# A change to a kernel

A Trainium2 kernel in raw Bass. Each change is traced through the code before it is run; then its result is given, and at the end why.

## The inputs

From the reference program:

~~~python
kernel_name = 'mk_adaln_attn_ffn_d1_seqx_r2_f6b2fd'
~~~

The reference program's inputs, by name, type and shape:

~~~text
x: float32 [8, 512, 512]
itok_B_0_30: int32 [8]
condB_zX: float32 [8]
condB_zY: float32 [8]
condB_zR: float32 [8]
L0_cond_weights: float32 [32, 512, 512]
L0_attn_time_maa_k: float32 [1, 1, 512]
L0_attn_time_maa_v: float32 [1, 1, 512]
L0_attn_time_maa_r: float32 [1, 1, 512]
L0_attn_time_maa_g: float32 [1, 1, 512]
L0_attn_time_decay: float32 [16, 1]
L0_attn_time_faaaa: float32 [16, 1]
L0_attn_Wr: float32 [512, 512]
L0_attn_Wk: float32 [512, 512]
L0_attn_Wv: float32 [512, 512]
L0_attn_Wg: float32 [512, 512]
L0_attn_Wo: float32 [512, 512]
L0_attn_ln_w: float32 [512]
L0_attn_ln_b: float32 [512]
L0_ffn_Wr: float32 [512, 8]
L0_ffn_br: float32 [8]
L0_ffn_W1: float32 [8, 512, 512]
L0_ffn_b1: float32 [8, 512]
L0_ffn_W2: float32 [8, 512, 512]
L0_ffn_b2: float32 [8, 512]
~~~

## The kernel

This version passes the check below. Parts that the changes do not touch are left out, as marked.

~~~python
from contextlib import ExitStack
import numpy as np
import concourse.bass as bass
from concourse import mybir
F32 = mybir.dt.float32
F32R = mybir.dt.float32r
I32 = mybir.dt.int32
ACT = mybir.ActivationFunctionType
ALU = mybir.AluOpType
AX = mybir.AxisListType
P = 128
B, T, D = 8, 512, 512
KT = D // P
H, N = 16, 32
G = P // N
E = 8
CAP = B * T // E
EW = D + 4
META_GATE, META_TOKEN = D, D + 1
TRASH_ROWS = 2 * CAP
# ... lines 21 to 27 stand in the diff
C_EOFF = C_PRI + E
C_TOK = C_EOFF + E
C_TRASH = C_TOK + KT
CW = C_TRASH + 2 * KT
def shape_constants():
# ... lines 33 to 36 left out
    parts = [p == q, p < q, p // N == q // N, np.maximum(q - p - 1, 0), q > p, q + 0 * p,
             P - 1 - p, one * (E - np.arange(E)), one * (CAP * np.arange(E)), B * T + KT * p + r,
             B * T + KT * p + r + 1, B * T + CAP + KT * p + r + 1]
# ... lines 40 to 42 left out
class Step:
    def __init__(self, reg, off):
        self.reg, self.off = reg, off
    def __sub__(self, k):
        return Step(self.reg, self.off - k)
    def __add__(self, k):
        return Step(self.reg, self.off + k)
    def at(self, per, k):
        return self.reg * per + (self.off * per + k)
    def exists(self):
        return not isinstance(self.reg, int) or 0 <= self.reg + self.off < B
    def index(self):
        return self.reg + self.off
def wait(eng, sem, value):
    if isinstance(value, int) and value <= 0:
        return
    eng.wait_ge(sem, value)
def build(nc, x, subj, zxyr, wcond, maa, wproj, wo, decay_heads, decay_rows, bonus, ln_wb, router_w,
# ... lines 61 to 63 left out
    with ctx:
        def sb(name, shape, dt=F32):
            return ctx.enter_context(nc.sbuf_tensor(name, shape, dt))
        def sb_a(name, shape, dt=F32):
            return attention_memory.enter_context(nc.sbuf_tensor(name, shape, dt))
        def sb_e(name, shape, dt=F32):
            return experts_memory.enter_context(nc.sbuf_tensor(name, shape, dt))
        def sem(name):
            return ctx.enter_context(nc.semaphore(name))
# ... lines 73 to 78 left out
        maa_sb = sb("maa_sb", [P, 4, KT])
# ... lines 80 to 85 left out
        zq = sb("zq", [P, 2, B])
        rw_sb = sb("rw_sb", [P, KT, E])
        rb_sb = sb("rb_sb", [P, E])
        subj_sb = sb("subj_sb", [1, B], I32)
# ... lines 90 to 93 left out
        trash = sb("trash", [P, KT])
        slot_i = sb("slot_i", [P, KT], I32)
        b1_sb = sb("b1_sb", [P, E, KT])
# ... lines 97 to 131 stand in the diff
        ht = sb_e("ht", [P, KT, CAP])
        ht_hi = sb_e("ht_hi", [P, KT, CAP], F32R)
        ht_lo = sb_e("ht_lo", [P, KT, CAP], F32R)
        res = sb_e("res", [P, 2, KT, D])
        b2_sb = sb_e("b2_sb", [P, 2, D])
        experts_memory.close()
        bank = [ctx.enter_context(nc.psum_tensor(f"bank{i}", [P, 512], F32)) for i in range(8)]
        LOW, HIGH = bank[:4], bank[4:]
# ... lines 140 to 145 left out
        s_xw = sem("s_xw")
        s_wp = [sem(f"s_wp{i}") for i in range(5)]
# ... lines 148 to 154 left out
        s_cond = sem("s_cond")
# ... lines 156 to 159 left out
        s_log = sem("s_log")
        s_pre = sem("s_pre")
        s_sc = sem("s_sc")
        s_ktr = sem("s_ktr")
        s_kv = sem("s_kv")
# ... lines 165 to 170 stand in the diff
        s_sq = sem("s_sq")
        s_sd = sem("s_sd")
        s_aff = sem("s_aff")
# ... lines 174 to 180 stand in the diff
        s_nrm = sem("s_nrm")
        s_wv = sem("s_wv")
        s_x1 = sem("s_x1")
# ... lines 184 to 188 left out
        s_rbd = sem("s_rbd")
# ... lines 190 to 208 left out
        block = ctx.enter_context(nc.Block())
        N_ZERO = 16 * (E + 2)
        N_TAB = 2 + 2 * H + 3
        n_cst, n_cst2 = 6 * 16, 5 * 16
        def used_wait(eng, b, p, tt):
            if tt < KT - 1:
# ... lines 215 to 220 stand in the diff
            with eng.Fori(0, B - 3) as i:
                body(Step(i, 2))
            for b in range(B - 1, B + 2):
                body(Step(0, b))
        def load_weights(sp, t, e):
            n = t.index() * 2 + e
            sp.dma_start(w_raw[:, e, 0, :, :],
                         w1[bass.ds(n, 1)].rearrange("a (k p) f -> p (a k) f", p=P)).then_inc(s_we[e], 16)
            sp.dma_start(w_raw[:, e, 1, :, :],
                         w2[bass.ds(n, 1)].rearrange("a (k p) f -> p (a k) f", p=P)).then_inc(s_we[e], 16)
        def load_rows(sp, t, e):
            n = t.index() * 2 + e
            sp.dma_start(rows_sb[:, e, :],
                         slots[bass.ds(n * CAP, CAP)].rearrange("(p r) c -> p (r c)", r=KT)).then_inc(s_ein[e], 16)
            sp.dma_start(b2_sb[:, e, :], b2[bass.ds(n, 1)].to_broadcast([P, D])).then_inc(s_ein[e], 16)
        @block.sync
        def _(sp):
# ... lines 238 to 241 left out
            sp.dma_start(bonus_sb[:], bonus.to_broadcast([P, H])).then_inc(s_cst, 16)
            sp.dma_start(maa_sb[:], maa).then_inc(s_cst, 16)
            sp.dma_start(zs[:], zxyr.to_broadcast([P, 3, B])).then_inc(s_cst, 16)
# ... lines 245 to 254 stand in the diff
            sp.dma_start(rb_sb[:], router_b.to_broadcast([P, E])).then_inc(s_cst2, 16)
            sp.dma_start(b1_sb[:], b1).then_inc(s_cst2, 16)
# ... lines 257 to 265 stand in the diff
                    wait(sp, s_lv, (b - 2).at(4, 4))
                    wait(sp, s_lq, (b - 2).at(4, 4))
                    wait(sp, s_store, (b - 2).at(16, 16))
                    sp.dma_start(x1h[:, 1:KT + 1, :],
                                 x[bass.ds((b - 1).index(), 1)].rearrange("a (p r) t -> (a p) r t", r=KT)
                                 ).then_inc(s_resid, 16)
                    sp.wait_ge(s_x1, (b - 1).at(4, 4))
                    sp.dma_start(out[bass.ds((b - 1).index() * T, T)].rearrange("(p r) t -> p r t", r=KT),
                                 x1h[:, 1:KT + 1, :]).then_inc(s_store, 16)
                    for lo, hi in ((1, 113), (113, P)):
                        sp.dma_start(x1h[lo:hi, 0, :], x1h[lo - 1:hi - 1, KT, :]).then_inc(s_halo, 16)
                    for lo, hi in ((0, 112), (112, P - 1)):
# ... lines 278 to 291 stand in the diff
                        load_weights(sp, Step(0, 0), e)
                body(Step(0, b))
            sp.wait_ge(s_scat, 64 * B + N_ZERO)
            for e in range(2):
                load_rows(sp, Step(0, 0), e)
            with sp.Fori(0, E // 2 - 1) as i:
                for e in range(2):
                    sp.wait_ge(s_wlo, Step(i, 0).at(4, 2 * e + 2))
                    load_weights(sp, Step(i, 1), e)
                for e in range(2):
                    sp.wait_ge(s_etr, Step(i, 0).at(8, 4 * e + 4))
                    sp.wait_ge(s_tok, Step(i, 0).at(8, 4 * e + 4))
                    sp.wait_ge(s_b2, Step(i, 0).at(8, 4 * e + 4))
                    load_rows(sp, Step(i, 1), e)
# ... lines 306 to 334 stand in the diff
                        ins.then_inc(s_used, 1)
            def output_product(b):
                pe.wait_ge(s_wp[4], 16)
                pe.wait_ge(s_z, b.at(4, 4))
                for r in range(KT):
                    nxt = b + 1
                    if nxt.exists():
                        pe.wait_ge(s_pev, nxt.at(16, 4 * PR_ + r + 1))
                    else:
# ... lines 344 to 350 stand in the diff
                for k in range(KT):
                    if (b + 2).exists():
                        wait(pe, s_pev, (b + 2).at(16, 4 * PG_ + k + 1))
# ... lines 354 to 359 left out
                    for r in range(KT):
                        last = pe.transpose(HIGH[k][:, r * P:(r + 1) * P], du[:, r, k * P:(k + 1) * P], ident)
                    last.then_inc(s_dtr, 1)
# ... lines 363 to 367 left out
                for k in range(KT):
                    pe.wait_ge(s_dev, b.at(4, k + 1))
                    for r in range(KT):
                        last = pe.matmul(LOW[0][:, r * E:(r + 1) * E], dut[:, k % 2, r * P:(r + 1) * P],
# ... lines 372 to 374 left out
            def prefix(b):
# ... lines 376 to 378 left out
                pe.matmul(LOW[1][:, 0:E], tri, cnt[:], start=True, stop=False, skip_group_check=True)
                pe.matmul(LOW[1][:, E:2 * E], ones[:], cnt[:], start=False, stop=True,
                          skip_group_check=True).then_inc(s_pre, 1)
            def scores(b, c):
                for g in range(KT):
# ... lines 384 to 386 left out
                        pe.wait_ge(s_dev, (b - 2).at(4, g + 1))
                    else:
                        pe.wait_ge(s_pev, b.at(16, 4 * PG_ + g + 1))
# ... lines 390 to 396 stand in the diff
                    wait(pe, s_st, b.at(5, (1, 2)[c - 1]))
                elif (b - 1).exists():
                    pe.wait_ge(s_x1, (b - 1).at(4, 3))
                else:
                    pe.wait_ge(s_pev, b.at(16, 4 * PR_ + 3))
            def k_transpose(b, c):
                bank_of_state(b, c)
                for g in range(KT):
                    last = pe.transpose(LOW[2][:, g * P:(g + 1) * P], kr[:, 0, g, c * P:(c + 1) * P], ident)
                last.then_inc(s_ktr, 1)
            def state_product(b, c):
                pe.wait_ge(s_kdec, b.at(3, c + 1))
                for g in range(KT):
                    last = pe.matmul(LOW[2][:, g * P:(g + 1) * P], kdec[:, g * P:(g + 1) * P],
# ... lines 411 to 421 left out
            def from_state(b, c):
# ... lines 423 to 425 left out
                for g in range(KT):
                    last = pe.matmul(LOW[c % 2][:, g * P:(g + 1) * P], state[:, c % 2, g, :], rdec[:, c % 2, g, :],
                                     start=g == 0, stop=False, skip_group_check=True)
                last.then_inc(s_inter, 1)
            def from_scores(b, c):
                if c == 0:
                    bank_of_y(b, 0)
                for g in range(KT):
                    pe.wait_ge(s_mask, b.at(16, 4 * c + g + 1))
                    for i in range(G):
                        h0 = g * P + i * N
                        last = pe.matmul(LOW[c % 2][i * N:(i + 1) * N, g * P:(g + 1) * P], v_sb[:, c, h0:h0 + N],
# ... lines 438 to 443 left out
            def cond_bank(b, m):
                if m > 0:
                    pe.wait_ge(s_hev, (b + 1).at(4, m))
                elif (b - 1).exists():
                    pe.wait_ge(s_x1, (b - 1).at(4, 4))
                else:
                    pe.wait_ge(s_pev, b.at(16, 4 * PR_ + 4))
            def body(b):
# ... lines 452 to 471 left out
                if b.exists():
                    project(b, PK_, LOW, free_k)
                    project(b, PR_, LOW, free_r)
                if (b - 1).exists():
                    output_product(b - 1)
                if b.exists():
                    project(b, PG_, HIGH, free_g)
                if (b - 2).exists():
                    logits(b - 2)
                if not b.exists():
                    if (b - 2).exists():
# ... lines 483 to 488 stand in the diff
                    if c > 0:
# ... lines 490 to 496 stand in the diff
                        variance(b, c - 1)
                    if c < KT - 1:
                        state_product(b, c)
# ... lines 500 to 502 left out
            for m in range(KT):
                if m == 0:
                    pe.wait_ge(s_cst, n_cst)
# ... lines 506 to 515 stand in the diff
                for k in range(KT):
                    if not first:
                        pe.wait_ge(s_relu, t.at(16, 8 * (e - 1) + 2 * k + 2))
                    for r in range(KT):
                        last = pe.transpose(LOW[k][:, r * P:(r + 1) * P], rows[:, r, k * P:(k + 1) * P], ident)
                    last.then_inc(s_etr, 1)
            def e_up(t, e):
                pe.wait_ge(s_wlo, t.at(4, 2 * e + 1))
                pe.wait_ge(s_xlo, t.at(8, 4 * e + 4))
                for k in range(KT):
                    for m in range(KT):
                        ins = split_product(LOW[m][:], w_hi[:, e, 0, k, m * P:(m + 1) * P],
# ... lines 528 to 531 left out
            def e_down(t, e, part, first):
                if part == 0:
                    pe.wait_ge(s_wlo, t.at(4, 2 * e + 2))
                for m in (2 * part, 2 * part + 1):
                    pe.wait_ge(s_hlo, t.at(8, 4 * e + m + 1))
                    for r in range(KT):
                        if m == 0 and not first:
                            pe.wait_ge(s_b2, t.at(8, 4 * (e - 1) + r + 1))
                        ins = split_product(HIGH[r][:], ht_hi[:, m, r * P:(r + 1) * P],
# ... lines 541 to 562 left out
        def _(act):
# ... lines 564 to 571 left out
            for g in range(KT):
                act.activation(rpow[:, g, :], cst[:, C_Q:C_Q + P], ACT.Exp,
                               scale=rate_p[:, 1, g:g + 1]).then_inc(s_exp, 1)
            act.activation(wpow[:], rate_p[:, 1, :], ACT.Exp, scale=float(P)).then_inc(s_exp, 1)
            def h_evac(b, m, src):
                if m == 0:
                    wait(act, s_mix, (b - 1).at(16, 16))
                act.wait_ge(s_cond, b.at(4, m + 1))
                act.activation(hs[:, m, 1:T + 1], src[:], ACT.Copy).then_inc(s_hev, 1)
            def w_high(t, e, w):
# ... lines 582 to 590 stand in the diff
                    if m == 0:
                        if p == PV_:
# ... lines 593 to 598 stand in the diff
                        act.activation(zt[:, m, :].rearrange("p (r q) -> p r q", r=KT),
                                       banks[m][:].rearrange("p (q r) -> p r q", r=KT), ACT.Gelu).then_inc(s_pev, 1)
                    else:
                        o = v_sb[:, m, :] if p == PV_ else kr[:, p - PK_, m, :]
                        act.activation(o, banks[m][:], ACT.Copy).then_inc(s_pev, 1)
# ... lines 604 to 609 stand in the diff
                act.wait_ge(s_tab, N_TAB)
                act.activation(lq[:, r % 2, :], x1h[:, r + 1, :], ACT.Identity, bias=zq[:, 1, bass.ds(b.index(), 1)],
                               scale=zq[:, 0, bass.ds(b.index(), 1)]).then_inc(s_lq, 1)
            def du_evac(b):
                for k in range(KT):
                    act.wait_ge(s_dtr, b.at(4, k + 1))
                    if k >= 2:
# ... lines 617 to 654 stand in the diff
                    act.wait_ge(s_z, b.at(4, c - 1))
                else:
                    wait(act, s_z, b.at(4, c - 2 + 1))
                act.activation(yc[:, c % 2, :], LOW[c % 2][:], ACT.Copy).then_inc(s_sq, 1)
                wait(act, s_nrm, b.at(8, 2 * c))
                act.activation(sq[:], LOW[c % 2][:], ACT.Square).then_inc(s_sq, 1)
# ... lines 661 to 666 stand in the diff
                    act.activation(y, y, ACT.Identity, bias=lnwb[:, 1, g:g + 1], scale=lnwb[:, 0, g:g + 1]).then_inc(s_aff, 1)
            attention_bodies(act, body)
            def e_evac(t, e):
                for k in range(KT):
                    act.wait_ge(s_etr, t.at(8, 4 * e + k + 1))
                    act.activation(xt_hi[:, k, :], LOW[k][:], ACT.Copy).then_inc(s_xhi, 1)
            def e_relu(t, e, first):
                for m in range(KT):
# ... lines 675 to 680 left out
                    act.activation(ht[:, m, :], LOW[m][:], ACT.Relu, bias=b1_col).then_inc(s_relu, 1)
# ... lines 682 to 701 left out
        def _(dve):
# ... lines 703 to 709 left out
            dve.tensor_scalar(blk_mean[:], blk, 1.0 / N, None, ALU.mult).then_inc(s_init, 1)
            dve.wait_ge(s_exp, 2)
            dve.tensor_scalar(rate_h[:, 1, :], rate_h[:, 0, :], HUGE_RATE, -1.0, ALU.min, ALU.mult).then_inc(s_tab, 1)
            dve.tensor_scalar(rate_p[:, 1, :], rate_p[:, 0, :], HUGE_RATE, -1.0, ALU.min, ALU.mult).then_inc(s_tab, 1)
            for h in range(H):
                d = decay[:, h // G, h % G, :]
                dve.wait_ge(s_exp, 2 + h + 1)
                dve.tensor_tensor(d, d, cst[:, C_GT:C_GT + P], ALU.mult).then_inc(s_tab, 1)
            for h in range(H):
                d = decay[:, h // G, h % G, :]
                dve.wait_ge(s_tab, 2 + h + 1)
                dve.scalar_tensor_tensor(d, ident, bonus_sb[:, h:h + 1], d, ALU.mult, ALU.add).then_inc(s_tab, 1)
            n_tab = N_TAB - 3
            dve.tensor_scalar(zq[:, 0, :], zs[:, 2, :], -1.0, None, ALU.mult).then_inc(s_tab, 1)
# ... lines 724 to 744 stand in the diff
                dve.tensor_tensor(lqr, lqr, y, ALU.mult).then_inc(s_lap, 1)
                dve.wait_ge(s_lap, b.at(20, 5 * r + 3))
                dve.scalar_tensor_tensor(lqr, lhr, zs[:, 0, bass.ds(s, 1)], lqr, ALU.mult, ALU.add).then_inc(s_lap, 1)
                dve.wait_ge(s_lap, b.at(20, 5 * r + 4))
                dve.wait_ge(s_lv, b.at(4, r + 1))
                dve.scalar_tensor_tensor(du[:, r, 0:D], lvr, zs[:, 1, bass.ds(s, 1)], lqr, ALU.mult,
                                         ALU.add).then_inc(s_lap, 1)
            def residual(b):
                dve.wait_ge(s_resid, b.at(16, 16))
                for r in range(KT):
                    dve.wait_ge(s_o, b.at(4, r + 1))
                    dve.tensor_tensor(x1h[:, r + 1, :], LOW[r][:], x1h[:, r + 1, :], ALU.add).then_inc(s_x1, 1)
# ... lines 757 to 760 left out
            def router(b, part):
# ... lines 762 to 769 left out
                mx, cm, se, gate, pn, en, keep, slot = (rs[:, i, :] for i in range(8))
# ... lines 771 to 815 left out
                a = step(dve.tensor_tensor(slot, slot, keep, ALU.mult))
                after(a)
                dve.wait_ge(s_scat, b.at(64, N_ZERO))
                a = step(dve.tensor_tensor(slot_i[:], slot, trash[:], ALU.add))
                assert a == 24
                step(dve.tensor_scalar(du[:, :, META_TOKEN], trash[:], 1.0 - B * T, None, ALU.add))
                after(25)
                step(dve.tensor_scalar(trash[:], trash[:], float(T), None, ALU.add))
                step(dve.tensor_copy(du[:, :, META_GATE], gate))
                for r in range(KT):
                    step(dve.tensor_scalar(du[:, r, 0:D], du[:, r, 0:D], gate[:, r:r + 1], None, ALU.mult))
# ... lines 827 to 839 stand in the diff
                    dve.wait_ge(s_pv, b.at(16, 4 * (c - 1) + i + 1))
                else:
                    wait(dve, s_pv, b.at(16, i - 3))
                dve.tensor_tensor(att[:, i, :], HIGH[i][:], decay[:, i, :, :].rearrange("p h q -> p (h q)"),
                                  ALU.mult).then_inc(s_mask, 1)
            def k_decay(b, c):
                dve.wait_ge(s_ktr, b.at(3, c + 1))
                wait(dve, s_kv, b.at(3, c))
                dve.tensor_tensor(kdec[:].rearrange("p (h n) -> p h n", n=N), LOW[2][:].rearrange("p (h n) -> p h n", n=N),
                                  kpow[:].unsqueeze(2).to_broadcast([P, H, N]), ALU.mult).then_inc(s_kdec, 1)
            def state_step(b, c):
                dve.wait_ge(s_kv, b.at(3, c + 1))
                new = st_new[:] if c else state[:, 1, :, :].rearrange("p g q -> p (g q)")
                if c == 0:
                    wait(dve, s_inter, b.at(3, 0))
                    wait(dve, s_wst, b.at(2, 0))
                dve.tensor_tensor(new.rearrange("p (g q) -> p g q", g=KT), LOW[2][:].rearrange("p (g q) -> p g q", g=KT),
                                  blk.unsqueeze(1).to_broadcast([P, KT, P]), ALU.mult).then_inc(s_st, 1)
                if c:
                    dve.wait_ge(s_st, b.at(5, 2 * c))
                    dve.wait_ge(s_wst, b.at(2, c))
                    dst = state[:, (c + 1) % 2, :, :].rearrange("p g q -> p (g q)")
                    dve.tensor_tensor(dst, st_new[:], st_old[:], ALU.add).then_inc(s_st, 1)
            def w_low(t, e, w):
                dve.wait_ge(s_whi, t.at(4, 2 * e + w + 1))
                dve.tensor_tensor(w_lo[:, e, w, :, :], w_raw[:, e, w, :, :], w_hi[:, e, w, :, :].bitcast(F32),
                                  ALU.subtract).then_inc(s_wlo, 1)
            def divide(b, c):
                dve.wait_ge(s_sd, b.at(4, c + 1))
                dve.reciprocal(sq[:], sq[:]).then_inc(s_nrm, 1)
# ... lines 870 to 925 stand in the diff
                dve.wait_ge(s_ein[e], t.at(32, 32))
                wait(dve, s_add[e], t.at(64, 0))
                dve.tensor_scalar(tok_f[:, e, :], rows[:, :, META_TOKEN], 0.0, None, ALU.is_equal).then_inc(s_tok, 1)
                dve.wait_ge(s_tok, t.at(8, 4 * e + 1))
                dve.tensor_tensor(tok_f[:, e, :], tok_f[:, e, :],
                                  cst[:, C_TRASH + e * KT:C_TRASH + (e + 1) * KT], ALU.mult).then_inc(s_tok, 1)
                dve.tensor_copy(gate_e[:, e, :], rows[:, :, META_GATE]).then_inc(s_tok, 1)
                dve.wait_ge(s_tok, t.at(8, 4 * e + 3))
                dve.scalar_tensor_tensor(tok_i[:, e, :], tok_f[:, e, :], -1.0, rows[:, :, META_TOKEN], ALU.add,
                                         ALU.add).then_inc(s_tok, 1)
            def x_low(t, e):
                for k in range(KT):
                    dve.wait_ge(s_xhi, t.at(8, 4 * e + k + 1))
                    dve.tensor_tensor(xt_lo[:, k, :], LOW[k][:], xt_hi[:, k, :].bitcast(F32),
                                      ALU.subtract).then_inc(s_xlo, 1)
# ... lines 941 to 968 left out
            with dve.Fori(0, E // 2 - 2) as i:
                pair(Step(i, 1), False)
            pair(Step(0, E // 2 - 1), True)
        @block.gpsimd
        def _(pool):
# ... lines 974 to 976 left out
            for e in range(2):
                at = B * T + e * CAP
                pool.dma_start(out[at:at + CAP].rearrange("(p r) c -> p r c", r=KT), du[:, :, 0:D]).then_inc(s_scat, 16)
            pool.wait_ge(s_cst2, n_cst2)
# ... lines 981 to 991 stand in the diff
                    wait(pool, s_inter, b.at(3, 0))
                pool.tensor_tensor(rdec[:, c % 2, :, :], kr[:, 1, :, c * P:(c + 1) * P], rpow[:], ALU.mult).then_inc(s_rdec, 1)
            def state_decay(b, c):
                pool.wait_ge(s_st, b.at(5, 2 * c - 1))
                pool.tensor_tensor(st_old[:].rearrange("p (g q) -> p g q", g=KT), state[:, c % 2, :, :],
                                   wpow[:].unsqueeze(2).to_broadcast([P, KT, P]), ALU.mult).then_inc(s_wst, 1)
            def z_product(b, c):
                pool.wait_ge(s_aff, b.at(16, 4 * c + 4))
                pool.wait_ge(s_pev, b.at(16, 16))
                q = P // KT
                z = zt[:].rearrange("p g (r q) -> p g r q", r=KT)[:, :, :, c * q:(c + 1) * q]
                pool.tensor_tensor(z, yc[:, c % 2, :].rearrange("p (g q r) -> p g r q", g=KT, r=KT), z,
                                   ALU.mult).then_inc(s_z, 1)
            def scatter(b):
                pool.wait_ge(s_rt, b.at(NR, NR))
                pool.sem_inc(s_pool_on, 1)
                pool.wait_ge(s_scat, N_ZERO)
                for r in range(KT):
# ... lines 1010 to 1018 stand in the diff
                if (b - 2).exists():
                    scatter(b - 2)
                if b.exists():
                    state_decay(b, 1)
# ... lines 1023 to 1029 stand in the diff
                pool.wait_ge(s_tok, t.at(8, 4 * e + 4))
                for r in range(KT):
                    pool.wait_ge(s_gate, t.at(8, 4 * e + r + 1))
                    pool.sem_inc(s_pool_on, 1)
                    pool.wait_ge(s_store, 16 * B)
                    pool.indirect_dma_start(out, bass.IndirectOffsetOnAxis(tok_i[:, e, r:r + 1], 0),
                                            res[:, e, r, :], None, compute_op=ALU.add).then_inc(s_add[e], 16)
            with pool.Fori(0, E // 2) as i:
                for e in range(2):
                    add_rows(Step(i, 0), e)
# ... lines 1040 to 1079 left out
~~~

## The check

Each version is built for the chip and then run in the instruction-level simulator with its race detector on. The run must end, and the outputs must be finite and agree with the reference within bounds. A version can fail by a data race, a semaphore race, a deadlock, NaN or inf, wrong values, a read of memory that it has not written, or a refusal by the build. The simulator fills memory that was never written with NaN and refuses most reads of bytes that still belong to an earlier tile.

## Change 1, to the kernel above

~~~diff
--- before.py
+++ after.py
@@ -21,7 +21,7 @@
 GN_EPS = 1e-5 * 64
 HUGE_RATE = 1e30
 PV_, PK_, PR_, PG_ = range(4)
-RING = 8
+RING = 4
 C_ID, C_TRI, C_BLK, C_LAG, C_GT, C_Q = (128 * i for i in range(6))
 C_TAIL = 6 * 128
 C_PRI = C_TAIL + 1
@@ -97,35 +97,40 @@
         tok_f = sb("tok_f", [P, 2, KT])
         tok_i = sb("tok_i", [P, 2, KT], I32)
         gate_e = sb("gate_e", [P, 2, KT])
-        wts = sb_a("wts", [P, 5, KT, D])
-        xw = sb_a("xw", [P, 2, KT * EW])
+        p_hi = sb_a("p_hi", [P, 4, KT, D], F32R)
+        p_lo = sb_a("p_lo", [P, 4, KT, D], F32R)
+        wo_sb = sb_a("wo_sb", [P, KT, D])
+        with ExitStack() as overlaid:
+            xw = overlaid.enter_context(nc.sbuf_tensor("xw", [P, 2, KT, T], F32))
+        mix_hi = sb_a("mix_hi", [P, RING, T], F32R)
+        mix_lo = sb_a("mix_lo", [P, RING, T], F32R)
         hs = sb_a("hs", [P, KT, T + 1])
-        mix = sb_a("mix", [P, RING, T])
         kr = sb_a("kr", [P, 2, KT, T])
         v_sb = sb_a("v_sb", [P, KT, D])
         decay = sb_a("decay", [P, KT, G, P])
         att = sb_a("att", [P, KT, G * P])
-        rbd = sb_a("rbd", [P, 2, KT, G, P])
+        rbd = sb_a("rbd", [P, KT, G, P])
         rdec = sb_a("rdec", [P, 2, KT, P])
         kdec = sb_a("kdec", [P, D])
         state = sb_a("state", [P, 2, KT, P])
         st_new = kdec
         st_old = sb_a("st_old", [P, D])
+        mixed = (kdec, st_old)
         zt = sb_a("zt", [P, KT, T])
         yc = sb_a("yc", [P, 2, D])
         sq = sb_a("sq", [P, D])
         x1h = sb_a("x1h", [P, KT + 2, D])
         du = sb_a("du", [P, KT, EW])
-        lh = sb_a("lh", [P, 2, D])
-        lv = sb_a("lv", [P, 2, D])
-        lq = sb_a("lq", [P, 2, D])
+        rpow = sb_a("rpow", [P, KT, P])
+        lv, lq = att[:, 0:2, :], att[:, 2:4, :]
+        lh = rdec[:].rearrange("p c g q -> p c (g q)")
         dut = lh
-        rpow = sb_a("rpow", [P, KT, P])
+        p_raw = (att[:], zt[:], x1h[:, 0:KT, :], kr[:, 1, :, :])
         attention_memory.close()
         w_raw = sb_e("w_raw", [P, 2, 2, KT, D])
-        sb_e("o_weights", [P, KT, D])
+        w_hi = sb_e("w_hi", [P, 2, 2, KT, D], F32R)
+        sb_e("under_wo_sb", [P, KT, D])
         rows_sb = sb_e("rows_sb", [P, 2, KT * EW])
-        w_hi = sb_e("w_hi", [P, 2, 2, KT, D], F32R)
         w_lo = sb_e("w_lo", [P, 2, 2, KT, D], F32R)
         xt_hi = sb_e("xt_hi", [P, KT, CAP], F32R)
         xt_lo = sb_e("xt_lo", [P, KT, CAP], F32R)
@@ -165,6 +170,8 @@
         s_inter = sem("s_inter")
         s_pv = sem("s_pv")
         s_var = sem("s_var")
+        s_phi = sem("s_phi")
+        s_mhi = sem("s_mhi")
         s_pev = sem("s_pev")
         s_hev = sem("s_hev")
         s_dev = sem("s_dev")
@@ -174,7 +181,9 @@
         s_lq = sem("s_lq")
         s_rex = sem("s_rex")
         s_diff = sem("s_diff")
+        s_mixed = sem("s_mixed")
         s_mix = sem("s_mix")
+        s_plo = sem("s_plo")
         s_mask = sem("s_mask")
         s_kdec = sem("s_kdec")
         s_st = sem("s_st")
@@ -215,6 +224,9 @@
                 wait(eng, s_used, b.at(12, 3 * p + tt + 1))
             else:
                 wait(eng, s_proj, b.at(16, 4 * p + 4))
+        def after_attention(eng, b):
+            if b.exists():
+                eng.wait_ge(s_pv, b.at(16, 16))
         def attention_bodies(eng, body):
             for b in range(2):
                 body(Step(0, b))
@@ -245,10 +257,13 @@
             sp.wait_ge(s_subj, 16)
             def load_xw(b):
                 s = sp.value_load(subj_sb[0:1, bass.ds(b.index(), 1)], min_val=0, max_val=wcond.shape[0] - 1)
-                sp.dma_start(xw[:, 0, 0:KT * T],
-                             x[bass.ds(b.index(), 1)].rearrange("a (p r) t -> (a p) (r t)", r=KT)).then_inc(s_xw, 16)
-                sp.dma_start(xw[:, 1, 0:KT * T],
-                             wcond[bass.ds(s, 1)].rearrange("a (p r) t -> (a p) (r t)", r=KT)).then_inc(s_xw, 16)
+                xs = x[bass.ds(b.index(), 1)].rearrange("a (p r) t -> (a p) r t", r=KT)
+                ws = wcond[bass.ds(s, 1)].rearrange("a (p r) t -> (a p) r t", r=KT)
+                for r in range(KT):
+                    if (b - 1).exists():
+                        used_wait(sp, b - 1, PG_, r)
+                    sp.dma_start(xw[:, 0, r, :], xs[:, r, :]).then_inc(s_xw, 16)
+                    sp.dma_start(xw[:, 1, r, :], ws[:, r, :]).then_inc(s_xw, 16)
             load_xw(Step(0, 0))
             sp.dma_start(lnwb[:], ln_wb).then_inc(s_cst2, 16)
             sp.dma_start(rw_sb[:], router_w.rearrange("(k p) e -> p k e", p=P)).then_inc(s_cst2, 16)
@@ -257,9 +272,9 @@
             sp.dma_start(trash[:], consts[:, C_TOK:C_TOK + KT]).then_inc(s_cst2, 16)
             for p in range(5):
                 src = wproj[p] if p < 4 else wo
-                sp.dma_start(wts[:, p, :, :], src.rearrange("(k p) o -> p k o", p=P)).then_inc(s_wp[p], 16)
-            sp.wait_ge(s_cond, 4)
-            load_xw(Step(0, 1))
+                dst = p_raw[p] if p < 4 else wo_sb[:]
+                sp.dma_start(dst, src.rearrange("(k p) o -> p k o", p=P)).then_inc(s_wp[p], 16)
+            sp.wait_ge(s_plo, PR_ + 1)
             def body(b):
                 if (b - 1).exists():
                     wait(sp, s_lap, (b - 2).at(20, 20))
@@ -278,14 +293,13 @@
                         sp.dma_start(x1h[lo:hi, KT + 1, :], x1h[lo + 1:hi + 1, 1, :]).then_inc(s_halo, 16)
                     sp.dma_start(x1h[0:1, 0, :], x1h[0:1, 2, :]).then_inc(s_halo, 16)
                     sp.dma_start(x1h[P - 1:P, KT + 1, :], x1h[P - 1:P, KT - 1, :]).then_inc(s_halo, 16)
-                if (b + 2).exists():
-                    sp.wait_ge(s_cond, (b + 1).at(4, 4))
-                    load_xw(b + 2)
+                if b.exists() and (b + 1).exists():
+                    load_xw(b + 1)
             for b in range(2):
                 body(Step(0, b))
-            with sp.Fori(0, B - 4) as i:
+            with sp.Fori(0, B - 3) as i:
                 body(Step(i, 2))
-            for b in range(B - 2, B + 2):
+            for b in range(B - 1, B + 2):
                 if b == B:
                     sp.wait_ge(s_proj, 16 * B)
                     for e in range(2):
@@ -306,29 +320,30 @@
             sp.wait_ge(s_store, 16 * B)
         @block.tensor
         def _(pe):
+            def split_product(dst, lhs_hi, lhs_lo, rhs_hi, rhs_lo, start, stop):
+                pe.matmul(dst, lhs_hi, rhs_hi, start=start, stop=False)
+                pe.matmul(dst, lhs_hi, rhs_lo, start=False, stop=False)
+                return pe.matmul(dst, lhs_lo, rhs_hi, start=False, stop=stop)
             def cond_tile(b, m, dst):
-                xv = xw[:, 0, 0:KT * T].rearrange("p (r t) -> p r t", r=KT)
-                wv = xw[:, 1, 0:KT * T].rearrange("p (r t) -> p r t", r=KT)
                 if m == 0:
-                    pe.wait_ge(s_xw, b.at(32, 32))
+                    pe.wait_ge(s_xw, b.at(128, 128))
                 for r in range(KT):
-                    last = pe.matmul(dst[:], xv[:, r, m * P:(m + 1) * P], wv[:, r, :], start=r == 0, stop=r == KT - 1)
+                    last = pe.matmul(dst[:], xw[:, 0, r, m * P:(m + 1) * P], xw[:, 1, r, :], start=r == 0, stop=r == KT - 1)
                 last.then_inc(s_cond, 1)
             def project(b, p, banks, free):
-                wait(pe, s_wp[p], 16)
-                if p == PV_:
-                    pe.wait_ge(s_wv, 3)
+                pe.wait_ge(s_plo, p + 1)
                 for tt in range(KT):
                     pe.wait_ge(s_mix, b.at(16, 4 * p + tt + 1))
-                    mx = mix[:, (4 * p + tt) % RING, :]
+                    j = (4 * p + tt) % RING
                     for m in range(KT):
                         if tt == 0:
                             free(m)
+                        ms = slice(m * P, (m + 1) * P)
                         if p == PV_:
-                            lhs, rhs = mx[:, m * P:(m + 1) * P], wts[:, p, tt, :]
+                            operands = (mix_hi[:, j, ms], mix_lo[:, j, ms], p_hi[:, p, tt, :], p_lo[:, p, tt, :])
                         else:
-                            lhs, rhs = wts[:, p, tt, m * P:(m + 1) * P], mx
-                        ins = pe.matmul(banks[m][:], lhs, rhs, start=tt == 0, stop=tt == KT - 1)
+                            operands = (p_hi[:, p, tt, ms], p_lo[:, p, tt, ms], mix_hi[:, j, :], mix_lo[:, j, :])
+                        ins = split_product(banks[m][:], *operands, tt == 0, tt == KT - 1)
                         if tt == KT - 1:
                             ins.then_inc(s_proj, 1)
                     if tt < KT - 1:
@@ -344,7 +359,7 @@
                         wait(pe, s_sd, b.at(4, 4))
                         wait(pe, s_st, b.at(5, 5))
                     for k in range(KT):
-                        last = pe.matmul(LOW[r][:], zt[:, k, r * P:(r + 1) * P], wts[:, 4, k, :],
+                        last = pe.matmul(LOW[r][:], zt[:, k, r * P:(r + 1) * P], wo_sb[:, k, :],
                                          start=k == 0, stop=k == KT - 1)
                     last.then_inc(s_o, 1)
             def logits(b):
@@ -390,7 +405,7 @@
                     if g == 0:
                         pe.wait_ge(s_rbd, b.at(16, 4 * c + 4))
                     pe.matmul(HIGH[g][:], kr[:, 0, g, c * P:(c + 1) * P],
-                              rbd[:, c % 2, g, :, :].rearrange("p i q -> p (i q)"), start=True,
+                              rbd[:, g, :, :].rearrange("p i q -> p (i q)"), start=True,
                               stop=True).then_inc(s_sc, 1)
             def bank_of_state(b, c):
                 if c > 0:
@@ -483,6 +498,9 @@
                         prefix(b - 2)
                     return
                 for c in range(KT):
+                    if c == KT - 1 and (b + 1).exists():
+                        cond_bank(b, c)
+                        cond_tile(b + 1, c, LOW[3])
                     scores(b, c)
                     if c < KT - 1:
                         k_transpose(b, c)
@@ -490,7 +508,7 @@
                         from_scores(b, c - 1)
                     elif (b - 2).exists():
                         prefix(b - 2)
-                    if (b + 1).exists():
+                    if c < KT - 1 and (b + 1).exists():
                         cond_bank(b, c)
                         cond_tile(b + 1, c, LOW[3])
                     if c > 0:
@@ -506,10 +524,6 @@
                     pe.wait_ge(s_init, 2)
                 cond_tile(Step(0, 0), m, LOW[m])
             attention_bodies(pe, body)
-            def split_product(dst, lhs_hi, lhs_lo, rhs_hi, rhs_lo, start, stop):
-                pe.matmul(dst, lhs_hi, rhs_hi, start=start, stop=False)
-                pe.matmul(dst, lhs_hi, rhs_lo, start=False, stop=False)
-                return pe.matmul(dst, lhs_lo, rhs_hi, start=False, stop=stop)
             def e_transpose(t, e, first):
                 pe.wait_ge(s_ein[e], t.at(32, 32))
                 rows = rows_sb[:, e, :].rearrange("p (r c) -> p r c", r=KT)
@@ -582,9 +596,27 @@
                 if w == 0:
                     act.wait_ge(s_we[e], t.at(32, 32))
                 act.activation(w_hi[:, e, w, :, :], w_raw[:, e, w, :, :], ACT.Copy).then_inc(s_whi, 1)
+            def mix_high(b, t):
+                j = t - RING
+                if t == 0:
+                    act.wait_ge(s_cond, b.at(4, 4))
+                used_wait(act, b if j >= 0 else b - 1, (j % 16) // 4, j % 4)
+                act.wait_ge(s_mixed, b.at(16, t + 1))
+                act.activation(mix_hi[:, t % RING, :], mixed[t % 2][:], ACT.Copy).then_inc(s_mhi, 1)
+            def p_high(p):
+                if p == PV_:
+                    act.wait_ge(s_wv, 3)
+                else:
+                    act.wait_ge(s_wp[p], 16)
+                act.activation(p_hi[:, p, :, :], p_raw[p], ACT.Copy).then_inc(s_phi, 1)
+            p_high(PV_)
             act.wait_ge(s_init, 2)
             for m in range(KT):
                 h_evac(Step(0, 0), m, LOW[m])
+            for t in range(KT):
+                mix_high(Step(0, 0), t)
+            for p in (PK_, PR_, PG_):
+                p_high(p)
             def proj_evac(b, p, banks):
                 for m in range(KT):
                     act.wait_ge(s_proj, b.at(16, 4 * p + m + 1))
@@ -593,6 +625,7 @@
                             wait(act, s_pv, b.at(16, 0))
                         if p == PR_:
                             wait(act, s_rbd, b.at(16, 0))
+                            act.wait_ge(s_plo, PG_ + 1)
                         if p == PG_:
                             wait(act, s_o, b.at(4, 0))
                     if p == PG_:
@@ -604,6 +637,7 @@
             def lap_factor(b, r):
                 if r == 0:
                     act.wait_ge(s_x1, b.at(4, 4))
+                    after_attention(act, b + 1)
                 if r >= 2:
                     act.wait_ge(s_lap, b.at(20, 5 * (r - 2) + 5))
                 act.sem_inc(s_act_on, 1)
@@ -617,38 +651,64 @@
                         act.wait_ge(s_log, b.at(4, k - 1))
                     act.activation(dut[:, k % 2, :], HIGH[k][:], ACT.Copy).then_inc(s_dev, 1)
             def body(b):
-                if b.exists():
+                now, before, last = b.exists(), (b - 1).exists(), (b - 2).exists()
+                if last:
+                    lap_factor(b - 2, 0)
+                    lap_factor(b - 2, 1)
+                if now:
+                    mix_high(b, 4)
+                    mix_high(b, 5)
                     proj_evac(b, PV_, HIGH)
-                if (b - 1).exists():
+                if before:
                     deviation(b - 1, KT - 1)
-                if not b.exists() and (b - 1).exists():
+                if not now and before:
                     act.wait_ge(s_pv, 16 * B)
                     for e in range(2):
                         for w in range(2):
                             w_high(Step(0, 0), e, w)
-                if (b - 2).exists():
-                    lap_factor(b - 2, 0)
-                    lap_factor(b - 2, 1)
-                if b.exists():
+                if now:
+                    mix_high(b, 6)
+                if before:
+                    affine(b - 1, KT - 1)
+                if now:
+                    mix_high(b, 7)
+                if last:
+                    lap_factor(b - 2, 2)
+                if now:
+                    mix_high(b, 8)
                     proj_evac(b, PK_, LOW)
-                if (b - 2).exists():
-                    lap_factor(b - 2, 2)
+                    mix_high(b, 9)
+                if last:
                     lap_factor(b - 2, 3)
-                if b.exists():
+                if now:
+                    mix_high(b, 10)
+                    mix_high(b, 11)
                     proj_evac(b, PR_, LOW)
+                    for t in range(12, 16):
+                        mix_high(b, t)
                     proj_evac(b, PG_, HIGH)
                 if (b - 2).exists():
                     du_evac(b - 2)
                     act.wait_ge(s_rt, (b - 2).at(NR, 3))
                     act.activation(lg[:, 2, :, :], lg[:, 1, :, :], ACT.Exp).then_inc(s_rex, 1)
                 if b.exists():
-                    for c in range(KT + 1):
+                    for c in range(KT):
+                        if c == KT - 1 and (b + 1).exists():
+                            h_evac(b + 1, c, LOW[3])
+                            mix_high(b + 1, 0)
                         if c > 0:
                             squares(b, c - 1)
-                        if c < KT and (b + 1).exists():
+                        if c < KT - 1 and (b + 1).exists():
                             h_evac(b + 1, c, LOW[3])
-                        if 0 < c < KT:
+                        if c == KT - 1 and (b + 1).exists():
+                            mix_high(b + 1, 1)
+                        if c > 0:
                             deviation(b, c - 1)
+                            affine(b, c - 1)
+                    if (b + 1).exists():
+                        mix_high(b + 1, 2)
+                        mix_high(b + 1, 3)
+                    squares(b, KT - 1)
             def squares(b, c):
                 act.wait_ge(s_pv, b.at(16, 4 * c + 4))
                 if c >= 2:
@@ -661,6 +721,7 @@
             def deviation(b, c):
                 act.wait_ge(s_var, b.at(4, c + 1))
                 act.activation(sq[:], LOW[c % 2][:], ACT.Sqrt, bias=eps[:]).then_inc(s_sd, 1)
+            def affine(b, c):
                 act.wait_ge(s_nrm, b.at(8, 2 * c + 2))
                 for g in range(KT):
                     y = yc[:, c % 2, g * P:(g + 1) * P]
@@ -724,21 +785,29 @@
             dve.tensor_tensor(zq[:, 1, :], zs[:, 0, :], zs[:, 1, :], ALU.add).then_inc(s_tab, 1)
             dve.wait_ge(s_tab, n_tab + 2)
             dve.scalar_tensor_tensor(zq[:, 1, :], zq[:, 1, :], -2.0, zs[:, 2, :], ALU.mult, ALU.add).then_inc(s_tab, 1)
-            def mixing(b, p):
-                for tt in range(KT):
-                    j = 4 * p + tt - RING
-                    m = mix[:, (4 * p + tt) % RING, :]
-                    if p == PV_:
-                        dve.wait_ge(s_hev, b.at(4, tt + 1))
-                    used_wait(dve, b if j >= 0 else b - 1, (j % 16) // 4, j % 4)
-                    dve.tensor_tensor(m, hs[:, tt, 0:T], hs[:, tt, 1:T + 1], ALU.subtract).then_inc(s_diff, 1)
-                    dve.wait_ge(s_diff, b.at(16, 4 * p + tt + 1))
-                    dve.scalar_tensor_tensor(m, m, maa_sb[:, p, tt:tt + 1], hs[:, tt, 1:T + 1],
-                                             ALU.mult, ALU.add).then_inc(s_mix, 1)
+            def mixed_tile(b, t):
+                p, tt = t // 4, t % 4
+                m = mixed[t % 2][:]
+                if p == PV_:
+                    dve.wait_ge(s_hev, b.at(4, tt + 1))
+                dve.tensor_tensor(m, hs[:, tt, 0:T], hs[:, tt, 1:T + 1], ALU.subtract).then_inc(s_diff, 1)
+                dve.wait_ge(s_diff, b.at(16, t + 1))
+                dve.scalar_tensor_tensor(m, m, maa_sb[:, p, tt:tt + 1], hs[:, tt, 1:T + 1],
+                                         ALU.mult, ALU.add).then_inc(s_mixed, 1)
+            def mixed_low(b, t):
+                dve.wait_ge(s_mhi, b.at(16, t + 1))
+                dve.tensor_tensor(mix_lo[:, t % RING, :], mixed[t % 2][:], mix_hi[:, t % RING, :].bitcast(F32),
+                                  ALU.subtract).then_inc(s_mix, 1)
+            def p_low(p):
+                dve.wait_ge(s_phi, p + 1)
+                dve.tensor_tensor(p_lo[:, p, :, :], p_raw[p], p_hi[:, p, :, :].bitcast(F32),
+                                  ALU.subtract).then_inc(s_plo, 1)
             def laplacian(b, r):
                 y = x1h[:, r + 1, :]
                 s = b.index()
                 lhr, lvr, lqr = lh[:, r % 2, :], lv[:, r % 2, :], lq[:, r % 2, :]
+                if r == 0:
+                    after_attention(dve, b + 1)
                 dve.tensor_tensor(lhr[:, 1:D - 1], y[:, 0:D - 2], y[:, 2:D], ALU.add).then_inc(s_lap, 1)
                 dve.tensor_scalar(lhr[:, 0:D:D - 1], y[:, 1:D - 1:D - 3], 2.0, None, ALU.mult).then_inc(s_lap, 1)
                 dve.wait_ge(s_lq, b.at(4, r + 1))
@@ -827,13 +896,10 @@
                 assert n[0] == NR
             def r_spread(b, c):
                 dve.wait_ge(s_pev, b.at(16, 12))
-                if c >= 2:
-                    dve.wait_ge(s_sc, b.at(16, 4 * (c - 2) + 4))
-                else:
-                    wait(dve, s_sc, b.at(16, 4 * (c - 2) + 4))
+                wait(dve, s_sc, b.at(16, 4 * c))
                 for i in range(G):
                     hp = slice(i * N, (i + 1) * N)
-                    dve.tensor_copy(rbd[hp, c % 2, :, i, :], kr[hp, 1, :, c * P:(c + 1) * P]).then_inc(s_rbd, 1)
+                    dve.tensor_copy(rbd[hp, :, i, :], kr[hp, 1, :, c * P:(c + 1) * P]).then_inc(s_rbd, 1)
             def mask(b, c, i):
                 dve.wait_ge(s_sc, b.at(16, 4 * c + i + 1))
                 if c > 0:
@@ -870,56 +936,70 @@
                 dve.wait_ge(s_nrm, b.at(8, 2 * c + 1))
                 dve.tensor_tensor(yc[:, c % 2, :], yc[:, c % 2, :], sq[:], ALU.mult).then_inc(s_nrm, 1)
             def body(b):
-                if (b - 2).exists():
+                now, before, last = b.exists(), (b - 1).exists(), (b - 2).exists()
+                if last:
                     dve.wait_ge(s_halo, (b - 2).at(96, 96))
                     dve.wait_ge(s_scat, (b - 2).at(64, N_ZERO))
-                for p in (PK_, PR_, PG_):
-                    if b.exists():
-                        mixing(b, p)
-                    if p == PK_ and (b - 1).exists():
+                for t in range(4, 16):
+                    if now:
+                        mixed_tile(b, t)
+                    if last and t in (4, 5, 9, 11):
+                        laplacian(b - 2, (4, 5, 9, 11).index(t))
+                    if t == 7 and before:
                         divide(b - 1, KT - 1)
-                    if (b - 2).exists():
-                        laplacian(b - 2, p - 1)
-                if (b - 2).exists():
-                    laplacian(b - 2, 3)
-                if b.exists():
+                    if now:
+                        mixed_low(b, t)
+                if now:
                     r_spread(b, 0)
-                    r_spread(b, 1)
-                if (b - 1).exists():
+                if before:
                     residual(b - 1)
-                if (b - 2).exists():
+                if last:
                     router(b - 2, 0)
-                if not b.exists() and (b - 1).exists():
+                if not now and before:
                     for e in range(2):
                         for w in range(2):
                             w_low(Step(0, 0), e, w)
-                if not b.exists():
+                if not now:
                     router(b - 2, 1)
                     return
                 for c in range(KT):
+                    v_mix = c == KT - 1 and (b + 1).exists()
+                    if v_mix:
+                        mixed_tile(b + 1, 0)
                     for i in range(G):
                         mask(b, c, i)
                         if i == 0 and c < KT - 1:
                             k_decay(b, c)
-                    if c < 2:
-                        r_spread(b, c + 2)
+                        if i == 1 and v_mix:
+                            mixed_low(b + 1, 0)
                     if c < KT - 1:
+                        r_spread(b, c + 1)
                         state_step(b, c)
+                    if v_mix:
+                        mixed_tile(b + 1, 1)
                     if c > 0:
                         divide(b, c - 1)
-                    if c == 0 and (b - 2).exists():
+                    if c == 0 and last:
                         router(b - 2, 1)
-                if (b + 1).exists():
-                    mixing(b + 1, PV_)
+                    if v_mix:
+                        mixed_low(b + 1, 1)
+                        for t in (2, 3):
+                            mixed_tile(b + 1, t)
+                            mixed_low(b + 1, t)
             dve.wait_ge(s_cst2, n_cst2)
-            wv = wts[:, PV_, :, :].rearrange("p k (h n) -> p k h n", n=N)
+            wv = p_raw[PV_].rearrange("p k (h n) -> p k h n", n=N)
             dve.wait_ge(s_wp[PV_], 16)
             dve.tensor_reduce(vmean[:], wv, AX.X, ALU.add).then_inc(s_wv, 1)
             dve.wait_ge(s_wv, 1)
             dve.tensor_scalar(vmean[:], vmean[:], 1.0 / N, None, ALU.mult).then_inc(s_wv, 1)
             dve.wait_ge(s_wv, 2)
             dve.tensor_tensor(wv, wv, vmean[:].unsqueeze(3).to_broadcast([P, KT, H, N]), ALU.subtract).then_inc(s_wv, 1)
-            mixing(Step(0, 0), PV_)
+            p_low(PV_)
+            for t in range(KT):
+                mixed_tile(Step(0, 0), t)
+                mixed_low(Step(0, 0), t)
+            for p in (PK_, PR_, PG_):
+                p_low(p)
             attention_bodies(dve, body)
             def tokens(t, e):
                 rows = rows_sb[:, e, :].rearrange("p (r c) -> p r c", r=KT)
@@ -981,11 +1061,15 @@
             pool.wait_ge(s_exp, 2 + H + 1 + KT + 1)
             def vertical(b, r):
                 pool.wait_ge(s_halo, b.at(96, 96))
+                if r == 0:
+                    after_attention(pool, b + 1)
                 if r >= 2:
                     pool.wait_ge(s_lap, b.at(20, 5 * (r - 2) + 5))
                 pool.tensor_tensor(lv[:, r % 2, :], x1h[:, r, :], x1h[:, r + 2, :], ALU.add).then_inc(s_lv, 1)
             def r_decay(b, c):
                 pool.wait_ge(s_pev, b.at(16, 12))
+                if c == 1 and (b - 2).exists():
+                    pool.wait_ge(s_log, (b - 2).at(4, 4))
                 if c >= 3:
                     pool.wait_ge(s_inter, b.at(3, c - 2))
                 else:
@@ -1010,9 +1094,11 @@
                     pool.indirect_dma_start(slots, bass.IndirectOffsetOnAxis(slot_i[:, r:r + 1], 0),
                                             du[:, r, :], None).then_inc(s_scat, 16)
             def body(b):
-                if (b - 2).exists():
-                    for r in range(KT):
+                for r in range(KT):
+                    if (b - 2).exists():
                         vertical(b - 2, r)
+                    if r == 1 and (b - 1).exists():
+                        z_product(b - 1, KT - 1)
                 if b.exists():
                     r_decay(b, 1)
                     r_decay(b, 2)
@@ -1023,7 +1109,7 @@
                     z_product(b, 0)
                     r_decay(b, 3)
                     state_decay(b, 2)
-                    for c in range(1, KT):
+                    for c in range(1, KT - 1):
                         z_product(b, c)
             attention_bodies(pool, body)
             def add_rows(t, e):
~~~

### Trace

1. The hunks, in order.
- RING goes from 8 to 4.
- `wts` becomes `p_hi`/`p_lo`/`wo_sb`. `xw` is freed before `mix_hi`/`mix_lo` are allocated. `rbd` is single. `mixed` is (`kdec`, `st_old`), `lv`/`lq` lie in `att`, and `lh`/`dut` lie in `rdec`. `p_raw` lies in `att`, `zt`, `x1h`, `kr`. In experts memory `w_hi` moves ahead of `rows_sb`.
- New semaphores are `s_phi`, `s_mhi`, `s_mixed`, `s_plo`. `after_attention` is new.
- SP: `load_xw` issues eight DMAs, and the loop runs `B - 3`.
- PE: split projections, `cond_tile` 3 earlier, `rbd` index.
- ACT: `mix_high`, `p_high`, `affine` split off, new order.
- DVE: `mixed_tile`, `mixed_low`, `p_low`, new order.
- Pool: `vertical` waits, an `s_log` wait, `z_product` 3 moved.

2. Is `xw` safe under `mix`? `xw` is 2·4·512·4 = 16384 bytes; `mix_hi` and `mix_lo` are 8192 each. Row r of x lies on `mix_hi` slot r, and row r of wcond on `mix_lo` slot r. `load_xw(b+1)` waits `used_wait(sp, b, PG_, r)`, the last use of slot r. For b=0, r=0..3 that is `s_used` 10, 11, 12 and `s_proj` 16. `mix_high(b,0)` waits `s_cond` 4b+4, so all reads of `xw` are over. `mixed_low` follows through `s_mhi`. Eight DMAs give 128, and `b.at(128, 128)` asks for the full total. This closes.

3. Does the ring of four stall? `mix_high(b,4)` needs PV tt=0 used and `mix_high(b,7)` needs `s_proj` 16b+4; PE has those from tiles 0..3. `mix_high(b,8)` needs PK tt=0, which needs tile 4. ACT evacuates PK after tile 8, and tiles 4..7 suffice for it. Tile 12 needs PR tt=0, made from tile 8. For b=0, tiles 0..3 wait on -2, -1, 0 and 0, all skipped. No cycle.

4. Can the DVE and ACT orders lock? DVE at t=7 does `divide(b-1, 3)` after `mixed_low(6)`. ACT does deviation, `mix_high` 6, affine, `mix_high` 7, so `s_sd` comes before the divide and `s_nrm` before tile 7. `laplacian` 2 at t=9 needs `lap_factor` 2, issued before `mix_high` 8; `lap_factor` 3 comes before `mix_high` 10, and `laplacian` 3 is at t=11. At c=3 ACT does `h_evac` 3, `mix_high` 0, squares 2, `mix_high` 1, deviation 2; DVE does tile 0, masks with low 0, tile 1, divide 2, low 1. Each wait names an earlier item of the other queue. On Pool, `vertical` 0 and 1 do not need `z_product(b-1,3)`, and `vertical` 2, which stands behind it, waits for laplacian 0.

5. Are `kdec` and `st_old` free as mixing buffers? `state_step(b,2)` waits `s_kv` 3b+3 and `s_wst` 2b+2, then reads both, ahead of `mixed_tile(b+1,0)` on DVE. Pool next writes `st_old` after `s_st` 5(b+1)+1, which DVE gives after tile 15 of block b+1. ACT's read of tile t ends before `mixed_low(t)`, and tile t+2 comes after that. Closed by `dve.wait_ge(s_mhi, b.at(16, t + 1))`.

6. Are `lv`, `lq`, `lh` clear of attention? For `laplacian(b-2)`, all three engines wait `s_pv` of block b-1 at 16 in r=0. DVE masks of block b come after laplacian 3. `rdec` is rewritten after `s_log` of b-2. These are ordered.

7. Raw weights: `p_raw[0]` is in `att`, masked by DVE after `p_low(0)`. `kr[:, 1]` and `zt` are written by ACT after `s_plo` 4. `x1h` is loaded after `s_plo` 3. All four values are reached before the bodies need them.

8. `rbd` with one buffer: `r_spread(b,c)` waits `s_sc` 16b+4c, the end of scores c-1, and scores c waits `s_rbd` 16b+4c+4. This closes. The split products use the float32r operands that the experts already use.

9. Space, from the start of attention memory. Before: 40960+16512+16384 for weights, `xw`, `mix`, plus 16384 `rbd` and 12288 `lh`/`lv`/`lq`, 102528 in all. After: 73728+16384+8192 = 98304. It fits if the old did.

10. The experts' overlay moves. `w_raw` lies on `p_hi` and is loaded after `s_proj` 16B. `w_hi` lies on `p_lo`, written later still. `w_lo` is 90240..123008, over `hs`, `kr`, `v_sb` and, counted without padding, 112 bytes of `decay`; ACT waited `s_pv` 16B before `s_whi`. These close.

11. Where does `b2_sb` fall? Experts: `xt` ends at 139392, the three `ht` tensors at 163968, `res` at 180352, `b2_sb` at 184448. Attention now, counted without padding: `hs` 90112, `kr` 98320, `v_sb` 114704, `decay` 122896, `att` 131088, `rbd` 139280, `rdec` 147472, `kdec` 151568, `state` 153616, `st_old` 157712, `zt` 159760, `yc` 167952, `sq` 172048, `x1h` 174096..186384. So by this count `b2_sb` covers `x1h` from byte 6256 to 10352, i.e. rows 3, 4 and the start of row 5. Before the change, by the same count, `x1h` was 166032..178320 and `du` 178320..186576, so `b2_sb` lay wholly on `du`.

12. Who orders the last store against that load? SP in body(B) issues `out[...] <- x1h[:, 1:KT + 1, :]` with `s_store`, reading rows 3 and 4. Body(B+1) has no `s_store` wait, since `(b - 1).exists()` is false. Then come `sp.wait_ge(s_scat, 64 * B + N_ZERO)` and `load_rows`, which writes `b2_sb`. The old bytes were `du`, whose readers that very wait covers. The new bytes are read by the store, and SP's only `s_store` 16B wait stands after the experts.

13. Could another chain carry it? `s_scat` comes from `scatter(B-1)`, which waits `s_rt`; laplacian waits `s_halo`, `s_lv`, `s_lq`. None counts the store. The halo DMAs follow the store on the same queue, but the Trainium skill on DMA says completion is not FIFO per issuing engine and only the completion semaphore orders DMAs. Parts of `router` are left out and could hold a wait; the printed lines show none. `pool.wait_ge(s_store, 16 * B)` in `add_rows` comes after the rows were loaded.

14. Weighing: the rings, aliases and orders of the attention loop close. A pair remains, the store reading `x1h` rows 3 and 4 of the last block and the `b2_sb` load writing the same bytes. The store is old enough that values would probably survive, so the expected report is an unordered access. The forecast is a data race, held back by the left-out router lines.

Verdict before the run: it fails with a data race (chance of passing: 39 in 100).

### Result

The version passed the check.

## Why change 1 passed

A near version read memory that it had not written, or went out of bounds:

~~~text
RuntimeError: Attempt to read data for sbuf tensor w_lo (id: 59) accessed memory that's potentially conflicting with
  - att (line 68, 
~~~

From that version to this one:

~~~diff
--- before.py
+++ after.py
@@ -108,6 +108,6 @@
         kr = sb_a("kr", [P, 2, KT, T])
         v_sb = sb_a("v_sb", [P, KT, D])
+        decay = sb_a("decay", [P, KT, G, P])
         att = sb_a("att", [P, KT, G * P])
-        decay = sb_a("decay", [P, KT, G, P])
         rbd = sb_a("rbd", [P, KT, G, P])
         rdec = sb_a("rdec", [P, 2, KT, P])
~~~

The tightest place is where `w_lo` ends. Expert memory puts `w_raw`, `w_hi`, `under_wo_sb` and `rows_sb` before it: 32768 + 32768 + 8192 + 16512 = 90240, so `w_lo` ends at 123008. Counted without padding, attention memory up to `v_sb` ends at 122896. By this count the next tensor therefore shares 112 bytes with `w_lo`.

In this version that tensor is `decay`. Its last readers are the masks of block B-1, which DVE issues before `w_low`. ACT also runs `act.wait_ge(s_pv, 16 * B)` before the `w_high` whose `s_whi` `w_low` waits for. Nothing writes `decay` afterwards.

In the near version `att` stood there, and `lv, lq = att[:, 0:2, :], att[:, 2:4, :]` keeps `att` in use until body(B+1), two bodies past its last mask. DVE writes `w_lo` in body(B), while Pool's `vertical(b - 2, r)` in body(B+1) writes `lv` for block B-1. The message, a read of `w_lo` potentially conflicting with `att`, fits that late write. `lv` as the exact writer is likely, since the message names only the tensors. The line that prevents it is `decay = sb_a("decay", ...)` standing before `att`. The rule about bytes of another tensor comes from the message.

The trace in hindsight. Steps 13 and 14 went wrong. The overlap of `b2_sb` with `x1h` recounts correctly, and step 12 is right that SP has no direct `s_store` wait there, but that missing wait was turned into the forecast. The run reported no race. Step 13 itself named the halo DMAs, issued on the same queue after the store. `s_halo` leads through laplacian, `s_rt` and `s_scat` to `load_rows`. Whether the simulator orders the store through that queue is not shown, so the forecast assumed a checker rule untested.

Step 13 also took too much from the Trainium skill's DMA page. Completion is not FIFO per issuing engine, but the same page says that within one queue of one DMA engine a later descriptor's completion guarantees that an earlier one has finished reading. The store only reads `x1h`, and the halo DMAs over 112 partitions behind it use all 16 engines by the page's rule for k. By that rule the full `s_halo` count covers the store's reads on a chip too (not run). The passing version still has this pair of accesses.

Step 10 reached the real risk, "112 bytes of `decay`", and closed it with the `s_pv` wait. It never said why `decay` is safe there and `att` is not: `lv` and `lq` are written again in body(B+1). The printed allocation order and `vertical(b - 2, r)` showed that.

To carry over. When scratch is aliased onto an existing tensor and two overlaid regions are re-laid, compute the boundary overlaps in bytes and compare the last access through every alias with the first write of the overlying tensor.
